# Gated cross-attention block followed by a top-2 mixture-of-experts feed-forward layer

A Trainium2 kernel in Tile, and a series of changes to it. Each change is traced through the code, then its result is given.

The kernel first walks four groups of four 128-token blocks: TensorE projects, scores and transposes into PSUM tiles, VectorE and ScalarE do the softmax, VectorE and GpSimd the normalizations, and the gated result is added into the resident `x_{g}` tiles. The normalized rows go to `xn_d` in DRAM and the router logits stay in SBUF, where VectorE picks two experts per token and, with TensorE matmuls, ranks the tokens of each expert and builds the slot tables `tok_of`, `gidx` and `wsel`. The second phase loops over eight experts of 640 slots each: rows are gathered by index, transposed into `bufT`, sent through gate, up and down matmuls, and stored to `y_d`. A last loop gathers two expert rows per token, scales them by `wsel` and adds them to the residual. All data passes through pool tiles, and the waits between engines and the reuse of slots follow from the tracked reads and writes of those tiles.

## The inputs

The reference program's inputs, by name, type and shape:

~~~text
x: float32 [16, 128, 256]
ctx_1024: float32 [16, 128, 256]
g_xattn: float32 [1]
g_ffn: float32 [1]
L0_xattn_wq: float32 [256, 256]
L0_xattn_bq: float32 [256]
L0_xattn_wk: float32 [256, 256]
L0_xattn_bk: float32 [256]
L0_xattn_wv: float32 [256, 256]
L0_xattn_bv: float32 [256]
L0_xattn_wo: float32 [256, 256]
L0_xattn_bo: float32 [256]
L0_ffn_ln_gamma: float32 [256]
L0_ffn_ln_beta: float32 [256]
L0_ffn_Wr: float32 [8, 256]
L0_ffn_W12: float32 [8, 2048, 256]
L0_ffn_W3: float32 [8, 256, 1024]
~~~

## The kernel

This version passes the check below.

~~~python
from contextlib import ExitStack
import concourse.bass as bass
import concourse.tile as tile
from concourse import mybir
from concourse.masks import make_identity
from concourse._compat import with_exitstack
F32 = mybir.dt.float32
BF16 = mybir.dt.bfloat16
I32 = mybir.dt.int32
AF = mybir.ActivationFunctionType
ALU = mybir.AluOpType
AX = mybir.AxisListType
PSUM = bass.MemoryType.PSUM
DRAM = bass.MemoryType.DRAM
P = 128
D = 256
DC = D // P
NB = 16
NT = NB * P
GB = 4
NG = NB // GB
GT = GB * P
H = 16
HD = D // H
NS = 4
E = 8
K = 2
FF = 1024
FC = FF // P
CAP = 640
CT = CAP // P
NA = E * CT
HALF = CAP // 2
LN_EPS = 1e-5
CLAMP = 10000.0
MASKED = -1e30
@with_exitstack
def flamingo_block(
    ctx: ExitStack,
    tc: tile.TileContext,
    x: bass.AP,
    ctxT: bass.AP,
    g_xattn: bass.AP,
    g_ffn: bass.AP,
    wqT: bass.AP,
    bq: bass.AP,
    wkT: bass.AP,
    bk: bass.AP,
    wvT: bass.AP,
    bv: bass.AP,
    woT: bass.AP,
    bo: bass.AP,
    gamma: bass.AP,
    beta: bass.AP,
    wrT: bass.AP,
    w12T: bass.AP,
    w3T: bass.AP,
    out: bass.AP,
):
    nc = tc.nc
    const = ctx.enter_context(tc.tile_pool(name="const", bufs=1))
    dram = ctx.enter_context(tc.tile_pool(name="dram", bufs=1, space=DRAM))
    wpool = ctx.enter_context(tc.tile_pool(name="wpool", bufs=2))
    xn_d = dram.tile([NT, D], F32, name="xn_d")
    y_d = dram.tile([E * CAP, D], F32, name="y_d")
    xs = []
    ctxs = []
    def load_group(g):
        xg = const.tile([P, GB, D], F32, name=f"x_{g}")
        nc.sync.dma_start(xg, x[g * GB : (g + 1) * GB].rearrange("b t d -> t b d"))
        xs.append(xg)
        cg = const.tile([P, DC, GT], F32, name=f"ctx_{g}")
        nc.sync.dma_start(
            cg, ctxT[:, g * GT : (g + 1) * GT].rearrange("(c p) t -> p c t", p=P)
        )
        ctxs.append(cg)
    def load_square(src, name):
        t = const.tile([P, DC, D], F32, name=name)
        nc.sync.dma_start(t, src.rearrange("(c p) o -> p c o", p=P))
        return t
    def load_col(src, name):
        t = const.tile([P, DC], F32, name=name)
        with nc.allow_non_contiguous_dma(reason="one bias per partition"):
            nc.scalar.dma_start(t, src.rearrange("(c p) -> p c", p=P))
        return t
    def load_row(src, name, n=D):
        t = const.tile([P, n], F32, name=name)
        nc.scalar.dma_start(t, src.partition_broadcast(P))
        return t
    load_group(0)
    wk_sb = load_square(wkT, "wk_sb")
    wq_sb = load_square(wqT, "wq_sb")
    wv_sb = load_square(wvT, "wv_sb")
    wo_sb = load_square(woT, "wo_sb")
    wr_sb = const.tile([P, DC, E], F32, name="wr_sb")
    nc.sync.dma_start(wr_sb, wrT.rearrange("(c p) e -> p c e", p=P))
    bk_sb = load_col(bk, "bk_sb")
    bq_sb = load_col(bq, "bq_sb")
    bv_sb = load_row(bv, "bv_sb")
    bo_sb = load_row(bo, "bo_sb")
    ga_sb = load_row(gamma, "ga_sb")
    be_sb = load_row(beta, "be_sb")
    gx_sb = load_row(g_xattn, "gx_sb", 1)
    gf_sb = load_row(g_ffn, "gf_sb", 1)
    for g in range(1, NG):
        load_group(g)
    def load_expert(e):
        w12 = wpool.tile([P, DC, 2 * FF], F32, tag="w12", name=f"w12_{e}")
        for c in range(DC):
            nc.sync.dma_start(w12[:, c, :], w12T[e, c * P : (c + 1) * P, :])
        w3 = wpool.tile([P, FC, D], F32, tag="w3", name=f"w3_{e}")
        nc.sync.dma_start(w3, w3T[e].rearrange("(c p) d -> p c d", p=P))
        return w12, w3
    weights = {0: load_expert(0), 1: load_expert(1)}
    ident = const.tile([P, P], F32, name="ident")
    make_identity(nc, ident)
    ident_b = const.tile([P, P], BF16, name="ident_b")
    nc.vector.tensor_copy(ident_b, ident)
    causal = const.tile([P, 4, P], BF16, name="causal")
    nc.gpsimd.memset(causal, 0.0)
    nc.gpsimd.affine_select(
        out=causal,
        in_=causal,
        compare_op=ALU.is_ge,
        fill=MASKED,
        base=0,
        pattern=[[0, 4], [-1, P]],
        channel_multiplier=1,
    )
    lower = const.tile([P, P], F32, name="lower")
    nc.gpsimd.memset(lower, 1.0)
    nc.gpsimd.affine_select(
        out=lower,
        in_=lower,
        compare_op=ALU.is_gt,
        fill=0.0,
        base=0,
        pattern=[[1, P]],
        channel_multiplier=-1,
    )
    ones = const.tile([P, P], F32, name="ones")
    nc.gpsimd.memset(ones, 1.0)
    iota_i = const.tile([P, P], I32, name="iota_i")
    nc.gpsimd.iota(iota_i, pattern=[[1, P]], base=0, channel_multiplier=0)
    iota_f = const.tile([P, P], F32, name="iota_f")
    nc.vector.tensor_copy(iota_f, iota_i)
    tok_i = const.tile([P, NB], I32, name="tok_i")
    nc.gpsimd.iota(tok_i, pattern=[[P, NB]], base=0, channel_multiplier=1)
    tok_f = const.tile([P, NB], F32, name="tok_f")
    nc.vector.tensor_copy(tok_f, tok_i)
    par = const.tile([P, 2], F32, name="par")
    idv = ident.rearrange("p (s a j) -> p s a j", s=NS, a=2)
    for a in range(2):
        nc.vector.tensor_reduce(par[:, a : a + 1], idv[:, :, a, :], AX.XY, ALU.add)
    minus_half = const.tile([P, GB], F32, name="minus_half")
    nc.gpsimd.memset(minus_half, -0.5)
    tgx = const.tile([P, 1], F32, name="tgx")
    nc.scalar.activation(tgx, gx_sb, AF.Tanh)
    tgf = const.tile([P, 1], F32, name="tgf")
    nc.scalar.activation(tgf, gf_sb, AF.Tanh)
    v_aug = const.tile([P, NB, H, HD + 1], F32, name="v_aug")
    nc.gpsimd.memset(v_aug[:, :, :, HD : HD + 1], 1.0)
    logits = const.tile([P, NB, E], F32, name="logits")
    tok_of = const.tile([P, NA], I32, name="tok_of")
    gidx = const.tile([P, K, NB], I32, name="gidx")
    wsel = const.tile([P, K, NB], F32, name="wsel")
    with tc.tile_pool(name="grp", bufs=2) as grp, tc.tile_pool(
        name="wk", bufs=3
    ) as wk, tc.tile_pool(name="small", bufs=4) as small, tc.tile_pool(
        name="ps_s", bufs=3, space=PSUM
    ) as ps_s, tc.tile_pool(name="ps_t", bufs=2, space=PSUM) as ps_t, tc.tile_pool(
        name="ps_o", bufs=1, space=PSUM
    ) as ps_o, tc.tile_pool(name="ps_m", bufs=2, space=PSUM) as ps_m:
        def norm_stats(src, n):
            st = small.tile([P, GB, 6], F32, tag="st", name="st")
            mv = small.tile([P, GB, 2], F32, tag="mv", name="mv")
            for i in range(n):
                nc.vector.bn_stats(st[:, i, :], src[:, i, :])
                nc.vector.bn_aggr(mv[:, i, :], st[:, i, :])
            ve = small.tile([P, GB], F32, tag="ve", name="ve")
            nc.vector.tensor_scalar(ve[:, :n], mv[:, :n, 1], LN_EPS, None, ALU.add)
            rs = small.tile([P, GB], F32, tag="rs", name="rs")
            nc.gpsimd.tensor_tensor(rs[:, :n], ve[:, :n], minus_half[:, :n], ALU.pow)
            return mv, rs
        def normalize(dst, src, mv, rs, i):
            nc.vector.tensor_scalar(
                dst, src, mv[:, i, 0:1], rs[:, i : i + 1], ALU.subtract, ALU.mult
            )
        for g in range(NG):
            xg = xs[g]
            cg = ctxs[g]
            keo = grp.tile([P, DC, GB, 2, P], F32, tag="keo", name=f"keo_{g}")
            for oc in range(DC):
                pk = ps_m.tile([P, GT], F32, tag="m", name=f"pk_{g}_{oc}")
                for c in range(DC):
                    nc.tensor.matmul(
                        pk,
                        lhsT=wk_sb[:, c, oc * P : (oc + 1) * P],
                        rhs=cg[:, c, :],
                        start=(c == 0),
                        stop=(c == DC - 1),
                    )
                for a in range(2):
                    nc.vector.tensor_scalar(
                        keo[:, oc, :, a, :],
                        pk.rearrange("p (b t) -> p b t", b=GB),
                        bk_sb[:, oc : oc + 1],
                        par[:, a : a + 1],
                        ALU.add,
                        ALU.mult,
                    )
            for b in range(GB):
                pv = ps_m.tile([P, D], F32, tag="m", name=f"pv_{g}_{b}")
                for c in range(DC):
                    nc.tensor.matmul(
                        pv,
                        lhsT=cg[:, c, b * P : (b + 1) * P],
                        rhs=wv_sb[:, c, :],
                        start=(c == 0),
                        stop=(c == DC - 1),
                    )
                nc.vector.tensor_tensor(
                    v_aug[:, g * GB + b, :, 0:HD],
                    pv.rearrange("p (h d) -> p h d", h=H),
                    bv_sb.rearrange("p (h d) -> p h d", h=H),
                    ALU.add,
                )
            mv, rs = norm_stats(xg, GB)
            xn = grp.tile([P, GB, D], F32, tag="xn", name=f"xn_{g}")
            for b in range(GB):
                normalize(xn[:, b, :], xg[:, b, :], mv, rs, b)
            xnT = grp.tile([P, DC, GT], F32, tag="xnT", name=f"xnT_{g}")
            for c in range(DC):
                pt = ps_m.tile([P, GT], F32, tag="m", name=f"pt_{g}_{c}")
                for b in range(GB):
                    nc.tensor.transpose(
                        pt[:, b * P : (b + 1) * P], xn[:, b, c * P : (c + 1) * P], ident
                    )
                nc.scalar.copy(xnT[:, c, :], pt)
            qT = grp.tile([P, DC, GT], F32, tag="qT", name=f"qT_{g}")
            for oc in range(DC):
                pq = ps_m.tile([P, GT], F32, tag="m", name=f"pq_{g}_{oc}")
                for c in range(DC):
                    nc.tensor.matmul(
                        pq,
                        lhsT=wq_sb[:, c, oc * P : (oc + 1) * P],
                        rhs=xnT[:, c, :],
                        start=(c == 0),
                        stop=(c == DC - 1),
                    )
                nc.vector.tensor_scalar(
                    qT[:, oc, :], pq, bq_sb[:, oc : oc + 1], HD**-0.5, ALU.add, ALU.mult
                )
            xn2 = grp.tile([P, GB, D], F32, tag="xn2", name=f"xn2_{g}")
            for b in range(GB):
                t = g * GB + b
                po = ps_o.tile([P, H, HD + 1], F32, tag="o", name=f"po_{t}")
                for s in range(NS):
                    rows = slice(32 * s, 32 * s + 32)
                    psc = ps_s.tile([P, 2 * DC, P], F32, tag="s", name=f"ps_{t}_{s}")
                    nc.tensor.matmul(psc, lhsT=ident_b, rhs=causal, start=True, stop=False)
                    for oc in range(DC):
                        nc.tensor.matmul(
                            psc[:, 2 * oc : 2 * oc + 2, :],
                            lhsT=qT[rows, oc, b * P : (b + 1) * P],
                            rhs=keo[rows, oc, b, :, :],
                            start=False,
                            stop=(oc == DC - 1),
                        )
                    mx = small.tile([P, 2 * DC], F32, tag="mx", name=f"mx_{t}_{s}")
                    nc.vector.tensor_reduce(mx, psc, AX.X, ALU.max)
                    pr = wk.tile([P, 2 * DC, P], F32, tag="pr", name=f"pr_{t}_{s}")
                    nc.vector.tensor_tensor(
                        pr, psc, mx.unsqueeze(2).to_broadcast([P, 2 * DC, P]), ALU.subtract
                    )
                    nc.scalar.activation(pr, pr, AF.Exp)
                    ppt = ps_t.tile([P, 2 * DC, P], F32, tag="t", name=f"pp_{t}_{s}")
                    for j in range(2 * DC):
                        nc.tensor.transpose(ppt[:, j, :], pr[:, j, :], ident)
                    prT = wk.tile([P, 2 * DC, P], F32, tag="prT", name=f"prT_{t}_{s}")
                    nc.scalar.copy(prT, ppt)
                    for j in range(2 * DC):
                        h = (j // 2) * (H // DC) + 2 * s + j % 2
                        nc.tensor.matmul(
                            po[:, h, :],
                            lhsT=prT[:, j, :],
                            rhs=v_aug[:, t, h, :],
                            start=True,
                            stop=True,
                        )
                rden = small.tile([P, H], F32, tag="rden", name=f"rden_{t}")
                nc.vector.reciprocal(rden, po[:, :, HD])
                o = wk.tile([P, H, HD], F32, tag="o", name=f"o_{t}")
                nc.vector.tensor_tensor(
                    o, po[:, :, 0:HD], rden.unsqueeze(2).to_broadcast([P, H, HD]), ALU.mult
                )
                of = o.rearrange("p h d -> p (h d)")
                pot = ps_m.tile([P, DC, P], F32, tag="m", name=f"pot_{t}")
                for c in range(DC):
                    nc.tensor.transpose(pot[:, c, :], of[:, c * P : (c + 1) * P], ident)
                oT = wk.tile([P, DC, P], F32, tag="oT", name=f"oT_{t}")
                nc.scalar.copy(oT, pot)
                pp = ps_m.tile([P, D], F32, tag="m", name=f"pp_{t}")
                for c in range(DC):
                    nc.tensor.matmul(
                        pp,
                        lhsT=oT[:, c, :],
                        rhs=wo_sb[:, c, :],
                        start=(c == 0),
                        stop=(c == DC - 1),
                    )
                att = wk.tile([P, D], F32, tag="att", name=f"att_{t}")
                nc.vector.tensor_tensor(att, pp, bo_sb, ALU.add)
                nc.vector.scalar_tensor_tensor(
                    xg[:, b, :], att, tgx[:, 0:1], xg[:, b, :], ALU.mult, ALU.add
                )
                x1 = xg[:, b : b + 1, :]
                mv, rs = norm_stats(x1, 1)
                hn = wk.tile([P, 1, D], F32, tag="hn", name=f"hn_{t}")
                normalize(hn[:, 0, :], xg[:, b, :], mv, rs, 0)
                mv, rs = norm_stats(hn, 1)
                h2 = wk.tile([P, D], F32, tag="h2", name=f"h2_{t}")
                normalize(h2, hn[:, 0, :], mv, rs, 0)
                nc.gpsimd.tensor_tensor(h2, h2, ga_sb, ALU.mult)
                nc.gpsimd.tensor_tensor(xn2[:, b, :], h2, be_sb, ALU.add)
                pxt = ps_m.tile([P, DC, P], F32, tag="m", name=f"pxt_{t}")
                for c in range(DC):
                    nc.tensor.transpose(
                        pxt[:, c, :], xn2[:, b, c * P : (c + 1) * P], ident
                    )
                x2T = wk.tile([P, DC, P], F32, tag="x2T", name=f"x2T_{t}")
                nc.scalar.copy(x2T, pxt)
                pl = ps_m.tile([P, E], F32, tag="m", name=f"pl_{t}")
                for c in range(DC):
                    nc.tensor.matmul(
                        pl,
                        lhsT=x2T[:, c, :],
                        rhs=wr_sb[:, c, :],
                        start=(c == 0),
                        stop=(c == DC - 1),
                    )
                nc.vector.tensor_scalar(
                    logits[:, t, :], pl, CLAMP, -CLAMP, ALU.min, ALU.max
                )
            nc.sync.dma_start(
                xn_d[g * GT : (g + 1) * GT, :].rearrange("(b t) d -> t b d", t=P), xn2
            )
        def rt(name, shape=(P, NB, E)):
            return small.tile(list(shape), F32, tag=name, name=name, bufs=1)
        def over_e(v):
            return v.unsqueeze(2).to_broadcast([P, NB, E])
        iota_e = iota_f[:, 0:E].unsqueeze(1).to_broadcast([P, NB, E])
        lmax = rt("lmax", (P, NB))
        nc.vector.tensor_reduce(lmax, logits, AX.X, ALU.max)
        z = rt("z")
        nc.vector.tensor_tensor(z, logits, over_e(lmax), ALU.subtract)
        probs = rt("probs")
        nc.scalar.activation(probs, z, AF.Exp)
        den = rt("den", (P, NB))
        nc.vector.tensor_reduce(den, probs, AX.X, ALU.add)
        nc.vector.tensor_scalar(den, den, 1e-12, None, ALU.add)
        nc.vector.reciprocal(den, den)
        nc.vector.tensor_tensor(probs, probs, over_e(den), ALU.mult)
        some = rt("some")
        nc.vector.tensor_scalar(some, probs, 0.0, None, ALU.is_gt)
        key = rt("key")
        nc.vector.tensor_tensor(key, z, some, ALU.mult)
        nc.vector.tensor_scalar(some, some, -1.0, 1e5, ALU.add, ALU.mult)
        nc.vector.tensor_tensor(key, key, some, ALU.add)
        onehot = []
        eidx = rt("eidx", (P, K, NB))
        for k in range(K):
            top = rt(f"top{k}", (P, NB))
            nc.vector.tensor_reduce(top, key, AX.X, ALU.max)
            cand = rt(f"cand{k}")
            nc.vector.tensor_tensor(cand, key, over_e(top), ALU.is_equal)
            nc.vector.tensor_scalar(cand, cand, -float(E), float(E), ALU.mult, ALU.add)
            nc.vector.tensor_tensor(cand, cand, iota_e, ALU.add)
            nc.vector.tensor_reduce(eidx[:, k, :], cand, AX.X, ALU.min)
            oh = rt(f"oh{k}")
            nc.vector.tensor_tensor(oh, iota_e, over_e(eidx[:, k, :]), ALU.is_equal)
            onehot.append(oh)
            if k + 1 < K:
                nc.vector.scalar_tensor_tensor(key, oh, -1e6, key, ALU.mult, ALU.add)
        used = rt("used")
        nc.vector.tensor_tensor(used, onehot[0], onehot[1], ALU.add)
        prank = ps_m.tile([P, NB, E], F32, tag="m", name="prank")
        nc.tensor.matmul(prank, lhsT=lower, rhs=used, start=True, stop=True)
        ptot = ps_m.tile([P, NB, E], F32, tag="m", name="ptot")
        nc.tensor.matmul(ptot, lhsT=ones, rhs=used, start=True, stop=True)
        base = rt("base")
        nc.vector.memset(base[:, 0, :], 0.0)
        for i in range(1, NB):
            nc.vector.tensor_tensor(
                base[:, i, :], ptot[:, i - 1, :], base[:, i - 1, :], ALU.add
            )
        rank_e = rt("rank_e")
        nc.vector.tensor_tensor(rank_e, prank, base, ALU.add)
        rank = rt("rank", (P, K, NB))
        tmp = rt("tmp")
        for k in range(K):
            nc.vector.tensor_tensor(tmp, onehot[k], rank_e, ALU.mult)
            nc.vector.tensor_reduce(rank[:, k, :], tmp, AX.X, ALU.add)
            nc.vector.tensor_tensor(tmp, onehot[k], probs, ALU.mult)
            nc.vector.tensor_reduce(wsel[:, k, :], tmp, AX.X, ALU.add)
        kept = rt("kept", (P, K, NB))
        nc.vector.tensor_scalar(kept, rank, float(CAP), None, ALU.is_lt)
        nc.vector.tensor_tensor(wsel, wsel, kept, ALU.mult)
        nc.vector.tensor_scalar(wsel, wsel, tgf[:, 0:1], None, ALU.mult)
        nc.vector.tensor_scalar(rank, rank, float(CAP - 1), None, ALU.min)
        gidx_f = rt("gidx_f", (P, K, NB))
        nc.vector.scalar_tensor_tensor(
            gidx_f, eidx, float(CAP), rank, ALU.mult, ALU.add
        )
        nc.vector.tensor_copy(gidx, gidx_f)
        quo = rt("quo", (P, K, NB))
        nc.vector.tensor_scalar(quo, rank, float(P), None, ALU.is_ge)
        for j in range(2, CT):
            nc.vector.scalar_tensor_tensor(
                quo, rank, float(P * j), quo, ALU.is_ge, ALU.add
            )
        slot_b = rt("slot_b", (P, K, NB))
        nc.vector.scalar_tensor_tensor(slot_b, quo, -float(P), rank, ALU.mult, ALU.add)
        slot_a = rt("slot_a", (P, K, NB))
        nc.vector.scalar_tensor_tensor(slot_a, eidx, float(CT), quo, ALU.mult, ALU.add)
        nc.vector.tensor_scalar(kept, kept, -1.0, -float(P), ALU.add, ALU.mult)
        nc.vector.tensor_tensor(slot_a, slot_a, kept, ALU.add)
        ptok = ps_m.tile([P, NA], F32, tag="m", name="ptok")
        for t in range(NB):
            for k in range(K):
                ohb = wk.tile([P, P], F32, tag="ohb", name=f"ohb_{t}_{k}")
                nc.vector.tensor_scalar(
                    ohb, iota_f, slot_b[:, k, t : t + 1], None, ALU.is_equal
                )
                oha = wk.tile([P, NA], F32, tag="oha", name=f"oha_{t}_{k}")
                nc.vector.tensor_scalar(
                    oha,
                    iota_f[:, 0:NA],
                    slot_a[:, k, t : t + 1],
                    tok_f[:, t : t + 1],
                    ALU.is_equal,
                    ALU.mult,
                )
                nc.tensor.matmul(
                    ptok,
                    lhsT=ohb,
                    rhs=oha,
                    start=(t == 0 and k == 0),
                    stop=(t == NB - 1 and k == K - 1),
                )
        nc.vector.tensor_copy(tok_of, ptok)
    with tc.tile_pool(name="ffn", bufs=2) as ffn, tc.tile_pool(
        name="gat", bufs=4
    ) as gat, tc.tile_pool(name="act", bufs=3) as act, tc.tile_pool(
        name="pf_t", bufs=2, space=PSUM
    ) as pf_t, tc.tile_pool(name="pf_g", bufs=2, space=PSUM) as pf_g, tc.tile_pool(
        name="pf_y", bufs=2, space=PSUM
    ) as pf_y:
        def gather_expert(e):
            bufT = ffn.tile([P, DC, CAP], F32, tag="bufT", name=f"bufT_{e}")
            for s in range(CT):
                a = e * CT + s
                xr = gat.tile([P, D], F32, tag="xr", name=f"xr_{a}")
                nc.gpsimd.indirect_dma_start(
                    out=xr,
                    out_offset=None,
                    in_=xn_d,
                    in_offset=bass.IndirectOffsetOnAxis(ap=tok_of[:, a : a + 1], axis=0),
                )
                pt = pf_t.tile([P, DC, P], F32, tag="t", name=f"pxr_{a}")
                for c in range(DC):
                    nc.tensor.transpose(pt[:, c, :], xr[:, c * P : (c + 1) * P], ident)
                nc.scalar.copy(bufT[:, :, s * P : (s + 1) * P], pt)
            return bufT
        bufT = gather_expert(0)
        for e in range(E):
            w12, w3 = weights.pop(e)
            hT = ffn.tile([P, FC, CAP], F32, tag="hT", name=f"hT_{e}")
            nxt = None
            for hf in range(2):
                cols = slice(hf * HALF, (hf + 1) * HALF)
                for f in range(FC):
                    pg = pf_g.tile([P, HALF], F32, tag="g", name=f"pg_{e}_{hf}_{f}")
                    pu = pf_g.tile([P, HALF], F32, tag="u", name=f"pu_{e}_{hf}_{f}")
                    for ps, f0 in ((pg, f * P), (pu, FF + f * P)):
                        for c in range(DC):
                            nc.tensor.matmul(
                                ps,
                                lhsT=w12[:, c, f0 : f0 + P],
                                rhs=bufT[:, c, cols],
                                start=(c == 0),
                                stop=(c == DC - 1),
                            )
                    sg = act.tile([P, HALF], F32, tag="sg", name=f"sg_{e}_{hf}_{f}")
                    nc.scalar.activation(sg, pg, AF.Silu)
                    nc.vector.tensor_tensor(hT[:, f, cols], pu, sg, ALU.mult)
                if hf == 0 and e + 1 < E:
                    nxt = gather_expert(e + 1)
            for s in range(CT):
                py = pf_y.tile([P, D], F32, tag="y", name=f"py_{e}_{s}")
                for f in range(FC):
                    nc.tensor.matmul(
                        py,
                        lhsT=hT[:, f, s * P : (s + 1) * P],
                        rhs=w3[:, f, :],
                        start=(f == 0),
                        stop=(f == FC - 1),
                    )
                ysb = act.tile([P, D], F32, tag="ysb", name=f"ysb_{e}_{s}")
                nc.vector.tensor_copy(ysb, py)
                r0 = e * CAP + s * P
                nc.sync.dma_start(y_d[r0 : r0 + P, :], ysb)
            if e + 2 < E:
                weights[e + 2] = load_expert(e + 2)
            bufT = nxt
        for t in range(NB):
            acc = xs[t // GB][:, t % GB, :]
            for k in range(K):
                yr = gat.tile([P, D], F32, tag=f"yr{k}", name=f"yr_{t}_{k}")
                nc.gpsimd.indirect_dma_start(
                    out=yr,
                    out_offset=None,
                    in_=y_d,
                    in_offset=bass.IndirectOffsetOnAxis(ap=gidx[:, k, t : t + 1], axis=0),
                )
                res = act.tile([P, D], F32, tag=f"res{k}", name=f"res_{t}_{k}")
                nc.vector.scalar_tensor_tensor(
                    res, yr, wsel[:, k, t : t + 1], acc, ALU.mult, ALU.add
                )
                acc = res
            nc.sync.dma_start(out[t], acc)
def _laid_out(inputs):
    import numpy as np
    a = {name: np.asarray(v) for name, v in inputs.items()}
    c = np.ascontiguousarray
    return [
        ("x", c(a["x"])),
        ("ctxT", c(a["ctx_1024"].reshape(NT, D).T)),
        ("g_xattn", c(a["g_xattn"])),
        ("g_ffn", c(a["g_ffn"])),
        ("wqT", c(a["L0_xattn_wq"].T)),
        ("bq", c(a["L0_xattn_bq"])),
        ("wkT", c(a["L0_xattn_wk"].T)),
        ("bk", c(a["L0_xattn_bk"])),
        ("wvT", c(a["L0_xattn_wv"].T)),
        ("bv", c(a["L0_xattn_bv"])),
        ("woT", c(a["L0_xattn_wo"].T)),
        ("bo", c(a["L0_xattn_bo"])),
        ("gamma", c(a["L0_ffn_ln_gamma"])),
        ("beta", c(a["L0_ffn_ln_beta"])),
        ("wrT", c(a["L0_ffn_Wr"].T)),
        ("w12T", c(a["L0_ffn_W12"].transpose(0, 2, 1))),
        ("w3T", c(a["L0_ffn_W3"].transpose(0, 2, 1))),
    ]
def kernel(**inputs):
    import concourse.bacc as _bacc
    import concourse.tile as _tile
    from concourse import mybir as _mybir
    from concourse.bass_utils import run_bass_kernel_spmd as _run
    nc = _bacc.Bacc("TRN2", target_bir_lowering=False, num_devices=1)
    arrays, args = {}, []
    for name, a in _laid_out(inputs):
        arrays[f"in_{name}_dram"] = a
        args.append(
            nc.dram_tensor(
                f"in_{name}_dram", a.shape, _mybir.dt.from_np(a.dtype), kind="ExternalInput"
            ).ap()
        )
    args.append(
        nc.dram_tensor("out_0_dram", (NB, P, D), _mybir.dt.float32, kind="ExternalOutput").ap()
    )
    with _tile.TileContext(nc) as tc:
        flamingo_block(tc, *args)
    r = _run(nc, [arrays], core_ids=[0])
    return r.results[0]["out_0_dram"]
~~~

## The check

Each version is built for the chip and then run in the instruction-level simulator with its race detector on. The run must end, and the outputs must be finite and agree with the reference within bounds. A version can fail by a data race (a PSUM bank conflict among them), a semaphore race, a deadlock, NaN or inf, wrong values, a read of memory that it has not written, or a refusal by the build. The simulator fills memory that was never written with NaN and refuses most reads of bytes that still belong to an earlier tile. Tile gives a tile its slot at its first write; tiles of one tag take their slots in the order in which the code first writes them, while other ready work may be reordered; a deadlock over slots is found when the kernel is built.

## Change 1, to the kernel above

~~~diff
--- before.py
+++ after.py
@@ -11,6 +11,7 @@
 ALU = mybir.AluOpType
 AX = mybir.AxisListType
 PSUM = bass.MemoryType.PSUM
+PE = mybir.EngineType.PE
 DRAM = bass.MemoryType.DRAM
 P = 128
 D = 256
@@ -31,6 +32,8 @@
 CT = CAP // P
 NA = E * CT
 HALF = CAP // 2
+HP = P // 2
+NW = 4
 LN_EPS = 1e-5
 CLAMP = 10000.0
 MASKED = -1e30
@@ -116,6 +119,8 @@
     make_identity(nc, ident)
     ident_b = const.tile([P, P], BF16, name="ident_b")
     nc.vector.tensor_copy(ident_b, ident)
+    zeros_b = const.tile([P, D], BF16, name="zeros_b")
+    nc.gpsimd.memset(zeros_b, 0.0)
     causal = const.tile([P, 4, P], BF16, name="causal")
     nc.gpsimd.memset(causal, 0.0)
     nc.gpsimd.affine_select(
@@ -164,6 +169,7 @@
     tok_of = const.tile([P, NA], I32, name="tok_of")
     gidx = const.tile([P, K, NB], I32, name="gidx")
     wsel = const.tile([P, K, NB], F32, name="wsel")
+    width = const.tile([1, E], I32, name="width")
     with tc.tile_pool(name="grp", bufs=2) as grp, tc.tile_pool(
         name="wk", bufs=3
     ) as wk, tc.tile_pool(name="small", bufs=4) as small, tc.tile_pool(
@@ -394,6 +400,15 @@
             nc.vector.tensor_tensor(
                 base[:, i, :], ptot[:, i - 1, :], base[:, i - 1, :], ALU.add
             )
+        count = rt("count", (P, E))
+        nc.vector.tensor_tensor(count, ptot[:, NB - 1, :], base[:, NB - 1, :], ALU.add)
+        over = rt("over", (P, E))
+        nc.vector.tensor_scalar(over, count, float(2 * P), None, ALU.is_gt)
+        for j in range(3, CT):
+            nc.vector.scalar_tensor_tensor(
+                over, count, float(P * j), over, ALU.is_gt, ALU.add
+            )
+        nc.vector.tensor_copy(width, over[0:1, :])
         rank_e = rt("rank_e")
         nc.vector.tensor_tensor(rank_e, prank, base, ALU.add)
         rank = rt("rank", (P, K, NB))
@@ -457,7 +472,7 @@
         name="pf_y", bufs=2, space=PSUM
     ) as pf_y:
         def gather_expert(e):
-            bufT = ffn.tile([P, DC, CAP], F32, tag="bufT", name=f"bufT_{e}")
+            bufT = ffn.tile([P, DC, 2, HALF], F32, tag="bufT", name=f"bufT_{e}")
             for s in range(CT):
                 a = e * CT + s
                 xr = gat.tile([P, D], F32, tag="xr", name=f"xr_{a}")
@@ -470,42 +485,58 @@
                 pt = pf_t.tile([P, DC, P], F32, tag="t", name=f"pxr_{a}")
                 for c in range(DC):
                     nc.tensor.transpose(pt[:, c, :], xr[:, c * P : (c + 1) * P], ident)
-                nc.scalar.copy(bufT[:, :, s * P : (s + 1) * P], pt)
+                nc.scalar.copy(
+                    bufT[:, :, :, s * HP : (s + 1) * HP],
+                    pt.rearrange("p c (h j) -> p c h j", h=2),
+                )
             return bufT
         bufT = gather_expert(0)
         for e in range(E):
             w12, w3 = weights.pop(e)
-            hT = ffn.tile([P, FC, CAP], F32, tag="hT", name=f"hT_{e}")
+            hT = ffn.tile([P, FC, 2, HALF], F32, tag="hT", name=f"hT_{e}")
+            nw = nc.tensor.value_load(width[0:1, e : e + 1], min_val=0, max_val=NW - 1)
             nxt = None
             for hf in range(2):
-                cols = slice(hf * HALF, (hf + 1) * HALF)
                 for f in range(FC):
                     pg = pf_g.tile([P, HALF], F32, tag="g", name=f"pg_{e}_{hf}_{f}")
                     pu = pf_g.tile([P, HALF], F32, tag="u", name=f"pu_{e}_{hf}_{f}")
-                    for ps, f0 in ((pg, f * P), (pu, FF + f * P)):
-                        for c in range(DC):
-                            nc.tensor.matmul(
-                                ps,
-                                lhsT=w12[:, c, f0 : f0 + P],
-                                rhs=bufT[:, c, cols],
-                                start=(c == 0),
-                                stop=(c == DC - 1),
-                            )
+                    for case in tc.Switch({PE: nw}, NW):
+                        n = HP * (case + 2)
+                        for ps, f0 in ((pg, f * P), (pu, FF + f * P)):
+                            for c in range(DC):
+                                nc.tensor.matmul(
+                                    ps[:, 0:n],
+                                    lhsT=w12[:, c, f0 : f0 + P],
+                                    rhs=bufT[:, c, hf, 0:n],
+                                    start=(c == 0),
+                                    stop=(c == DC - 1),
+                                )
                     sg = act.tile([P, HALF], F32, tag="sg", name=f"sg_{e}_{hf}_{f}")
                     nc.scalar.activation(sg, pg, AF.Silu)
-                    nc.vector.tensor_tensor(hT[:, f, cols], pu, sg, ALU.mult)
+                    nc.vector.tensor_tensor(hT[:, f, hf, :], pu, sg, ALU.mult)
                 if hf == 0 and e + 1 < E:
                     nxt = gather_expert(e + 1)
             for s in range(CT):
                 py = pf_y.tile([P, D], F32, tag="y", name=f"py_{e}_{s}")
-                for f in range(FC):
-                    nc.tensor.matmul(
-                        py,
-                        lhsT=hT[:, f, s * P : (s + 1) * P],
-                        rhs=w3[:, f, :],
-                        start=(f == 0),
-                        stop=(f == FC - 1),
-                    )
+                def down():
+                    for f in range(FC):
+                        nc.tensor.matmul(
+                            py,
+                            lhsT=hT[:, f, :, s * HP : (s + 1) * HP],
+                            rhs=w3[:, f, :],
+                            start=(f == 0),
+                            stop=(f == FC - 1),
+                        )
+                if s < 2:
+                    down()
+                else:
+                    for case in tc.Switch({PE: nw}, NW):
+                        if s < case + 2:
+                            down()
+                        else:
+                            nc.tensor.matmul(
+                                py, lhsT=ident_b, rhs=zeros_b, start=True, stop=True
+                            )
                 ysb = act.tile([P, D], F32, tag="ysb", name=f"ysb_{e}_{s}")
                 nc.vector.tensor_copy(ysb, py)
                 r0 = e * CAP + s * P
~~~

The change turns each expert's token count into a case number in `width`, selects gate, up and down matmuls by `tc.Switch`, and re-lays `bufT` and `hT` as two half-blocks. Two things are to be checked: whether every column of `pg` and `pu` that the `AF.Silu` activation and the multiply read has been written in each case, and whether the split `lhsT` slice of `hT` yields the rows of slot block `s` in order.

`pg` and `pu` are `[P, HALF]`, 320 columns, and the matmuls write `ps[:, 0:n]` with `n = HP * (case + 2)`, which is 128, 192, 256 or 320. The activation and the multiply read all 320. The router makes 2048 × 2 = 4096 assignments over 8 experts, so some expert has at most 512, its `nw` is at most 2 and its `n` at most 256. Columns 256 to 319 are then read without a write into that tile. This is a fault, but only a simulated run can meet it.

`hT` is `[P, FC, 2, HALF]`. The slice `hT[:, f, :, s * HP : (s + 1) * HP]` takes 64 columns of half 0 and then 64 of half 1, so the rows of block `s` come in order. The halves lie 320 elements apart, and they would merge into one run of 128 only at a distance of 64. A stationary operand takes one free dimension after its partitions, as every other `lhsT` here has. `down()` hands `nc.tensor.matmul` two, and the build refuses that call before anything runs.

Verdict: the build refuses it.

Result: the version was refused by the build.

~~~text
AssertionError: matmul: the stationary operand (lhsT) lowers to [[5120, 128], [320, 2], [1, 64]], which must be a [K, M] pattern with exactly one free dimension (got 3 dims including the partition dim); slice or rearrange lhsT so its free dims merge (the compiler back end: "RHS AP can only have one free dimension")
  line 604, in kernel: flamingo_block(tc, *args)
  line 531, in flamingo_block: down()
  line 523, in down: nc.tensor.matmul(
~~~

## Change 2, to the kernel above

~~~diff
--- before.py
+++ after.py
@@ -11,6 +11,7 @@
 ALU = mybir.AluOpType
 AX = mybir.AxisListType
 PSUM = bass.MemoryType.PSUM
+PE = mybir.EngineType.PE
 DRAM = bass.MemoryType.DRAM
 P = 128
 D = 256
@@ -31,6 +32,8 @@
 CT = CAP // P
 NA = E * CT
 HALF = CAP // 2
+HP = P // 2
+NW = 4
 LN_EPS = 1e-5
 CLAMP = 10000.0
 MASKED = -1e30
@@ -116,6 +119,8 @@
     make_identity(nc, ident)
     ident_b = const.tile([P, P], BF16, name="ident_b")
     nc.vector.tensor_copy(ident_b, ident)
+    zeros_b = const.tile([P, D], BF16, name="zeros_b")
+    nc.gpsimd.memset(zeros_b, 0.0)
     causal = const.tile([P, 4, P], BF16, name="causal")
     nc.gpsimd.memset(causal, 0.0)
     nc.gpsimd.affine_select(
@@ -164,6 +169,7 @@
     tok_of = const.tile([P, NA], I32, name="tok_of")
     gidx = const.tile([P, K, NB], I32, name="gidx")
     wsel = const.tile([P, K, NB], F32, name="wsel")
+    width = const.tile([1, E], I32, name="width")
     with tc.tile_pool(name="grp", bufs=2) as grp, tc.tile_pool(
         name="wk", bufs=3
     ) as wk, tc.tile_pool(name="small", bufs=4) as small, tc.tile_pool(
@@ -394,6 +400,15 @@
             nc.vector.tensor_tensor(
                 base[:, i, :], ptot[:, i - 1, :], base[:, i - 1, :], ALU.add
             )
+        count = rt("count", (P, E))
+        nc.vector.tensor_tensor(count, ptot[:, NB - 1, :], base[:, NB - 1, :], ALU.add)
+        over = rt("over", (P, E))
+        nc.vector.tensor_scalar(over, count, float(2 * P), None, ALU.is_gt)
+        for j in range(3, CT):
+            nc.vector.scalar_tensor_tensor(
+                over, count, float(P * j), over, ALU.is_gt, ALU.add
+            )
+        nc.vector.tensor_copy(width, over[0:1, :])
         rank_e = rt("rank_e")
         nc.vector.tensor_tensor(rank_e, prank, base, ALU.add)
         rank = rt("rank", (P, K, NB))
@@ -457,7 +472,7 @@
         name="pf_y", bufs=2, space=PSUM
     ) as pf_y:
         def gather_expert(e):
-            bufT = ffn.tile([P, DC, CAP], F32, tag="bufT", name=f"bufT_{e}")
+            bufT = ffn.tile([P, DC, CT, 2, HP], F32, tag="bufT", name=f"bufT_{e}")
             for s in range(CT):
                 a = e * CT + s
                 xr = gat.tile([P, D], F32, tag="xr", name=f"xr_{a}")
@@ -470,42 +485,57 @@
                 pt = pf_t.tile([P, DC, P], F32, tag="t", name=f"pxr_{a}")
                 for c in range(DC):
                     nc.tensor.transpose(pt[:, c, :], xr[:, c * P : (c + 1) * P], ident)
-                nc.scalar.copy(bufT[:, :, s * P : (s + 1) * P], pt)
+                nc.scalar.copy(
+                    bufT[:, :, s, :, :], pt.rearrange("p c (h j) -> p c h j", h=2)
+                )
             return bufT
         bufT = gather_expert(0)
         for e in range(E):
             w12, w3 = weights.pop(e)
-            hT = ffn.tile([P, FC, CAP], F32, tag="hT", name=f"hT_{e}")
+            hT = ffn.tile([P, FC, CT, 2, HP], F32, tag="hT", name=f"hT_{e}")
+            nw = nc.tensor.value_load(width[0:1, e : e + 1], min_val=0, max_val=NW - 1)
             nxt = None
             for hf in range(2):
-                cols = slice(hf * HALF, (hf + 1) * HALF)
                 for f in range(FC):
-                    pg = pf_g.tile([P, HALF], F32, tag="g", name=f"pg_{e}_{hf}_{f}")
-                    pu = pf_g.tile([P, HALF], F32, tag="u", name=f"pu_{e}_{hf}_{f}")
-                    for ps, f0 in ((pg, f * P), (pu, FF + f * P)):
-                        for c in range(DC):
-                            nc.tensor.matmul(
-                                ps,
-                                lhsT=w12[:, c, f0 : f0 + P],
-                                rhs=bufT[:, c, cols],
-                                start=(c == 0),
-                                stop=(c == DC - 1),
-                            )
-                    sg = act.tile([P, HALF], F32, tag="sg", name=f"sg_{e}_{hf}_{f}")
+                    pg = pf_g.tile([P, CT, HP], F32, tag="g", name=f"pg_{e}_{hf}_{f}")
+                    pu = pf_g.tile([P, CT, HP], F32, tag="u", name=f"pu_{e}_{hf}_{f}")
+                    for case in tc.Switch({PE: nw}, NW):
+                        m = case + 2
+                        for ps, f0 in ((pg, f * P), (pu, FF + f * P)):
+                            for c in range(DC):
+                                nc.tensor.matmul(
+                                    ps[:, 0:m, :],
+                                    lhsT=w12[:, c, f0 : f0 + P],
+                                    rhs=bufT[:, c, 0:m, hf, :],
+                                    start=(c == 0),
+                                    stop=(c == DC - 1),
+                                )
+                    sg = act.tile([P, CT, HP], F32, tag="sg", name=f"sg_{e}_{hf}_{f}")
                     nc.scalar.activation(sg, pg, AF.Silu)
-                    nc.vector.tensor_tensor(hT[:, f, cols], pu, sg, ALU.mult)
+                    nc.vector.tensor_tensor(hT[:, f, :, hf, :], pu, sg, ALU.mult)
                 if hf == 0 and e + 1 < E:
                     nxt = gather_expert(e + 1)
             for s in range(CT):
                 py = pf_y.tile([P, D], F32, tag="y", name=f"py_{e}_{s}")
-                for f in range(FC):
-                    nc.tensor.matmul(
-                        py,
-                        lhsT=hT[:, f, s * P : (s + 1) * P],
-                        rhs=w3[:, f, :],
-                        start=(f == 0),
-                        stop=(f == FC - 1),
-                    )
+                def down():
+                    for f in range(FC):
+                        nc.tensor.matmul(
+                            py,
+                            lhsT=hT[:, f, s, :, :].rearrange("p h j -> p (h j)"),
+                            rhs=w3[:, f, :],
+                            start=(f == 0),
+                            stop=(f == FC - 1),
+                        )
+                if s < 2:
+                    down()
+                else:
+                    for case in tc.Switch({PE: nw}, NW):
+                        if s < case + 2:
+                            down()
+                        else:
+                            nc.tensor.matmul(
+                                py, lhsT=ident_b, rhs=zeros_b, start=True, stop=True
+                            )
                 ysb = act.tile([P, D], F32, tag="ysb", name=f"ysb_{e}_{s}")
                 nc.vector.tensor_copy(ysb, py)
                 r0 = e * CAP + s * P
~~~

The change sizes the expert matmuls by a case number, taken from the token count and held in `width`, through `tc.Switch`, and stores `bufT` and `hT` by slot block, then half. Two things are to be checked: whether `bufT[:, c, 0:m, hf, :]` covers all the expert's occupied slots for the loaded `nw`, and whether the whole-tile reads of `pg` and `pu` touch only columns written into those same tiles.

`ptot` plus `base` at block 15 gives each expert's total on every partition, so `over[0:1, :]` is worked out from it. `over` counts how many of 256, 384 and 512 are exceeded, and `m = case + 2` blocks hold 128 × `m` slots. A count up to 256 gets 256 slots, up to 384 gets 384, up to 512 gets 512, and above that all 640. Both values of `hf` run, so every occupied slot is covered.

`pg` and `pu` hold 5 × 64 = 320 columns, and the matmuls write `64 * m` of them. The 4096 assignments over 8 experts average 512, so some expert has `m` at most 4 and leaves columns 256 to 319 unwritten. `nc.scalar.activation(sg, pg, AF.Silu)` reads them. The attention pools earlier used 3 + 2 + 1 + 2 = 8 banks, so if expert 0 is such an expert, those bytes of its first `pg` still belong to an earlier tile such as a `psc`; at a later expert they belong to such a tile or to an earlier `pg`.

The simulator refuses that read. A chip would not be harmed: the results land in blocks of `hT` from `m` on, which `down()` never reads.

Verdict: it reads memory that it has not written, or goes out of bounds.

Result: the version read memory that it had not written, or went out of bounds.

~~~text
RuntimeError: Attempt to read data for psum tensor pg_0_0_0_2829 (id: 257) accessed memory that's potentially conflicting with
  - ps_15_1_2386 (line 266, id: 239)
~~~

## Change 3, to the kernel above

~~~diff
--- before.py
+++ after.py
@@ -11,6 +11,7 @@
 ALU = mybir.AluOpType
 AX = mybir.AxisListType
 PSUM = bass.MemoryType.PSUM
+PE = mybir.EngineType.PE
 DRAM = bass.MemoryType.DRAM
 P = 128
 D = 256
@@ -31,6 +32,8 @@
 CT = CAP // P
 NA = E * CT
 HALF = CAP // 2
+HP = P // 2
+NW = 4
 LN_EPS = 1e-5
 CLAMP = 10000.0
 MASKED = -1e30
@@ -116,6 +119,8 @@
     make_identity(nc, ident)
     ident_b = const.tile([P, P], BF16, name="ident_b")
     nc.vector.tensor_copy(ident_b, ident)
+    zeros_b = const.tile([P, D], BF16, name="zeros_b")
+    nc.gpsimd.memset(zeros_b, 0.0)
     causal = const.tile([P, 4, P], BF16, name="causal")
     nc.gpsimd.memset(causal, 0.0)
     nc.gpsimd.affine_select(
@@ -164,6 +169,7 @@
     tok_of = const.tile([P, NA], I32, name="tok_of")
     gidx = const.tile([P, K, NB], I32, name="gidx")
     wsel = const.tile([P, K, NB], F32, name="wsel")
+    width = const.tile([1, E], I32, name="width")
     with tc.tile_pool(name="grp", bufs=2) as grp, tc.tile_pool(
         name="wk", bufs=3
     ) as wk, tc.tile_pool(name="small", bufs=4) as small, tc.tile_pool(
@@ -394,6 +400,15 @@
             nc.vector.tensor_tensor(
                 base[:, i, :], ptot[:, i - 1, :], base[:, i - 1, :], ALU.add
             )
+        count = rt("count", (P, E))
+        nc.vector.tensor_tensor(count, ptot[:, NB - 1, :], base[:, NB - 1, :], ALU.add)
+        over = rt("over", (P, E))
+        nc.vector.tensor_scalar(over, count, float(2 * P), None, ALU.is_gt)
+        for j in range(3, CT):
+            nc.vector.scalar_tensor_tensor(
+                over, count, float(P * j), over, ALU.is_gt, ALU.add
+            )
+        nc.vector.tensor_copy(width, over[0:1, :])
         rank_e = rt("rank_e")
         nc.vector.tensor_tensor(rank_e, prank, base, ALU.add)
         rank = rt("rank", (P, K, NB))
@@ -453,11 +468,11 @@
         name="gat", bufs=4
     ) as gat, tc.tile_pool(name="act", bufs=3) as act, tc.tile_pool(
         name="pf_t", bufs=2, space=PSUM
-    ) as pf_t, tc.tile_pool(name="pf_g", bufs=2, space=PSUM) as pf_g, tc.tile_pool(
+    ) as pf_t, tc.tile_pool(name="pf_g", bufs=1, space=PSUM) as pf_g, tc.tile_pool(
         name="pf_y", bufs=2, space=PSUM
     ) as pf_y:
         def gather_expert(e):
-            bufT = ffn.tile([P, DC, CAP], F32, tag="bufT", name=f"bufT_{e}")
+            bufT = ffn.tile([P, DC, CT, 2, HP], F32, tag="bufT", name=f"bufT_{e}")
             for s in range(CT):
                 a = e * CT + s
                 xr = gat.tile([P, D], F32, tag="xr", name=f"xr_{a}")
@@ -470,42 +485,62 @@
                 pt = pf_t.tile([P, DC, P], F32, tag="t", name=f"pxr_{a}")
                 for c in range(DC):
                     nc.tensor.transpose(pt[:, c, :], xr[:, c * P : (c + 1) * P], ident)
-                nc.scalar.copy(bufT[:, :, s * P : (s + 1) * P], pt)
+                nc.scalar.copy(
+                    bufT[:, :, s, :, :], pt.rearrange("p c (h j) -> p c h j", h=2)
+                )
             return bufT
+        gates, ups = [], []
+        for i in range(2):
+            for tiles, tag in ((gates, "g"), (ups, "u")):
+                ps = pf_g.tile([P, CT, HP], F32, tag=f"{tag}{i}", name=f"p{tag}_{i}")
+                nc.vector.memset(ps, 0.0)
+                tiles.append(ps)
         bufT = gather_expert(0)
         for e in range(E):
             w12, w3 = weights.pop(e)
-            hT = ffn.tile([P, FC, CAP], F32, tag="hT", name=f"hT_{e}")
+            hT = ffn.tile([P, FC, CT, 2, HP], F32, tag="hT", name=f"hT_{e}")
+            nw = nc.tensor.value_load(width[0:1, e : e + 1], min_val=0, max_val=NW - 1)
             nxt = None
             for hf in range(2):
-                cols = slice(hf * HALF, (hf + 1) * HALF)
                 for f in range(FC):
-                    pg = pf_g.tile([P, HALF], F32, tag="g", name=f"pg_{e}_{hf}_{f}")
-                    pu = pf_g.tile([P, HALF], F32, tag="u", name=f"pu_{e}_{hf}_{f}")
-                    for ps, f0 in ((pg, f * P), (pu, FF + f * P)):
-                        for c in range(DC):
-                            nc.tensor.matmul(
-                                ps,
-                                lhsT=w12[:, c, f0 : f0 + P],
-                                rhs=bufT[:, c, cols],
-                                start=(c == 0),
-                                stop=(c == DC - 1),
-                            )
-                    sg = act.tile([P, HALF], F32, tag="sg", name=f"sg_{e}_{hf}_{f}")
+                    pg, pu = gates[f % 2], ups[f % 2]
+                    for case in tc.Switch({PE: nw}, NW):
+                        m = case + 2
+                        for ps, f0 in ((pg, f * P), (pu, FF + f * P)):
+                            for c in range(DC):
+                                nc.tensor.matmul(
+                                    ps[:, 0:m, :],
+                                    lhsT=w12[:, c, f0 : f0 + P],
+                                    rhs=bufT[:, c, 0:m, hf, :],
+                                    start=(c == 0),
+                                    stop=(c == DC - 1),
+                                )
+                    sg = act.tile([P, CT, HP], F32, tag="sg", name=f"sg_{e}_{hf}_{f}")
                     nc.scalar.activation(sg, pg, AF.Silu)
-                    nc.vector.tensor_tensor(hT[:, f, cols], pu, sg, ALU.mult)
+                    nc.vector.tensor_tensor(hT[:, f, :, hf, :], pu, sg, ALU.mult)
                 if hf == 0 and e + 1 < E:
                     nxt = gather_expert(e + 1)
             for s in range(CT):
                 py = pf_y.tile([P, D], F32, tag="y", name=f"py_{e}_{s}")
-                for f in range(FC):
-                    nc.tensor.matmul(
-                        py,
-                        lhsT=hT[:, f, s * P : (s + 1) * P],
-                        rhs=w3[:, f, :],
-                        start=(f == 0),
-                        stop=(f == FC - 1),
-                    )
+                def down():
+                    for f in range(FC):
+                        nc.tensor.matmul(
+                            py,
+                            lhsT=hT[:, f, s, :, :].rearrange("p h j -> p (h j)"),
+                            rhs=w3[:, f, :],
+                            start=(f == 0),
+                            stop=(f == FC - 1),
+                        )
+                if s < 2:
+                    down()
+                else:
+                    for case in tc.Switch({PE: nw}, NW):
+                        if s < case + 2:
+                            down()
+                        else:
+                            nc.tensor.matmul(
+                                py, lhsT=ident_b, rhs=zeros_b, start=True, stop=True
+                            )
                 ysb = act.tile([P, D], F32, tag="ysb", name=f"ysb_{e}_{s}")
                 nc.vector.tensor_copy(ysb, py)
                 r0 = e * CAP + s * P
~~~

The change sizes the expert matmuls by `width` through `tc.Switch` and replaces the per-iteration `pg` and `pu` with four zeroed PSUM tiles used in alternation. Two things are to be checked: whether columns of `gates` and `ups` beyond `m` always hold written, finite values that reach no used output, and whether reuse of each tile is ordered after the activation and multiply that read it.

`nc.vector.memset(ps, 0.0)` writes all 320 columns of each of the four tiles before the expert loop, and afterwards only matmuls write them. The first matmul of a group clears written-bits over its whole bank but leaves the data of the columns that it does not write, as the Trainium skill states under "PSUM — Partial Sum Buffer". Columns from `64 * m` on hold zeros or products of an earlier expert, from gathered rows that exist for all five blocks. They pass through `AF.Silu` and the multiply into blocks `m` to 4 of `hT`. `down()` runs only for `s < 2` or `s < case + 2`, so it reads blocks below `m`; the others store zeros from `zeros_b`. `m` blocks cover every kept rank, since the thresholds 256, 384 and 512 each add one. A wider expert overwrites the leftovers through `start=(c == 0)`.

`gates[f % 2]` and `ups[f % 2]` are written at `f` and again at `f + 2`. Between them stand the activation reading `pg` and the multiply reading `pu`, both tracked accesses of the same tile, so the later matmuls wait for them. Each of the four tags has one tile and one slot, so none of the four waits for another tile of its tag. The banks are 2 + 4 + 2 = 8.

Verdict: it passes the check.

Result: the version passed the check.
